# A change to a kernel

A Trainium2 kernel in raw Bass. Each change is traced through the code before it is run; then its result is given, and at the end why.

## The inputs

From the reference program:

~~~python
kernel_name = 'mk_lm_tower_d2_tok_ids256_r4_55a10f'
~~~

The reference program's inputs, by name, type and shape:

~~~text
x: int32 [8, 1024]
L0_tok_emb1: float32 [128, 64]
L0_tok_emb2: float32 [128, 64]
L0_tok_W: float32 [64, 128]
L0_tok_b: float32 [64]
L0_ffn_W1: float32 [64, 256]
L0_ffn_b1: float32 [256]
L0_ffn_Wg: float32 [256, 8]
L0_ffn_bg: float32 [8]
L0_ffn_Wd: float32 [8, 256, 64]
L0_ffn_bd: float32 [8, 64]
L1_attn_w1: float32 [128, 64]
L1_attn_b1: float32 [128]
L1_attn_wd: float32 [128, 1, 5]
L1_attn_bd: float32 [128]
L1_attn_gamma: float32 [128]
L1_attn_beta: float32 [128]
L1_attn_rmean: float32 [128]
L1_attn_rvar: float32 [128]
L1_attn_A: float32 [128]
L1_attn_Bm: float32 [128, 8]
L1_attn_Cm: float32 [128, 8]
L1_attn_Dv: float32 [128]
L1_attn_w2: float32 [64, 128]
L1_attn_b2: float32 [64]
L1_ffn_Wr: float32 [64, 64]
L1_ffn_br: float32 [64]
L1_ffn_W1: float32 [64, 64, 128]
L1_ffn_b1: float32 [64, 128]
L1_ffn_W2: float32 [64, 128, 64]
L1_ffn_b2: float32 [64, 64]
~~~

## The kernel

This version passes the check below. Parts that the changes do not touch are left out, as marked.

~~~python
from contextlib import ExitStack
import concourse.bass as bass
from concourse import mybir
ALU = mybir.AluOpType
ACT = mybir.ActivationFunctionType
AX = mybir.AxisListType.X
F32 = mybir.dt.float32
BF16 = mybir.dt.bfloat16
F16 = mybir.dt.float16
I32 = mybir.dt.int32
U32 = mybir.dt.uint32
P = 128
D = 64
SEQS, SEQ = 8, 1024
T = SEQ // P
HALVES = 2
TH = SEQS * T // HALVES
VOCAB = 128
HID = 256
CH = HID // P
E8 = 8
TAPS = 5
STATE = 8
EX = 64
HID2 = 128
TOP = 2
LN_EPS = 1e-5
BN_EPS = 1e-5
BLOCKS = TH * P * TOP // P + EX
GROUP = 4
GROUPS = BLOCKS // GROUP
IN_RANGE = "an expert is a count of 1 to 64 first blocks at or before a block, less one"
RING = 4
SLOTS = BLOCKS * P
W65 = D + 1
PARTS = 3
EX_BITS = 6
STAGE_E = 16
RSQRT_SEED = 0x5F3759DF
RSQRT_FIT = (1.87634855, -1.25160037, 0.37525265)
def lm_tower(nc, a, out):
    ctx = ExitStack()
    with ctx:
        def sb(name, shape, dt=F32):
            return ctx.enter_context(nc.sbuf_tensor(name, shape, dt))
        def sem(name):
            return ctx.enter_context(nc.semaphore(name))
        idx_dram = nc.dram_tensor("idx_dram", [2, SEQS * SEQ], BF16)
        xs_dram = [nc.dram_tensor(f"xs_dram{h}", [SLOTS, 2 * D], F16) for h in range(HALVES)]
        ys_dram = [nc.dram_tensor(f"ys_dram{h}", [SLOTS, D], F32) for h in range(HALVES)]
        table_parts = sb("table_parts", [VOCAB, 3, 2, D], BF16)
        ffn_w1 = sb("ffn_w1", [P, PARTS, HID], BF16)
        ffn_b1 = sb("ffn_b1", [P, CH])
        ffn_wg = sb("ffn_wg", [P, CH, E8])
# ... lines 55 to 66 left out
        moe_br = sb("moe_br", [P, EX])
        moe_w1 = sb("moe_w1", [P, PARTS, EX, HID2], BF16)
        moe_b1 = sb("moe_b1", [HID2, EX])
        moe_w2 = sb("moe_w2", [HID2, EX, D])
        ident = sb("ident", [P, P])
        ident16 = sb("ident16", [P, P], F16)
        before = sb("before", [P, P], BF16)
        ones = sb("ones", [P, P], BF16)
        iota_p = sb("iota_p", [P, 1])
        iota_e = sb("iota_e", [P, EX])
# ... lines 77 to 115 left out
        def early(rows_, cols, dt=F32):
            v = gst[0:rows_, used[0] // (EX * (TH + 1) // 2), used[0] % (EX * (TH + 1) // 2):][:, 0:cols]
            used[0] += cols
            return v if dt == F32 else v.bitcast(dt)
# ... lines 120 to 156 left out
        wide = [ctx.enter_context(nc.psum_tensor(f"wide{i}", [P, 512], F32)) for i in range(4)]
        trp = [ctx.enter_context(nc.psum_tensor(f"trp{i}", [P, 512], F32)) for i in range(2)]
        outp = [ctx.enter_context(nc.psum_tensor(f"outp{i}", [P, 512], F32)) for i in range(2)]
# ... lines 160 to 180 left out
        LN = ("attention", "experts8", "ssm", "router")
# ... lines 182 to 205 left out
        w1_loaded, w1_split, b2_loaded, split_step = sem("w1_loaded"), sem("w1_split"), sem("b2_loaded"), sem("split_step")
        out_ready, out_stored = sem("out_ready"), sem("out_stored")
        N_TOK_LOADS, N_SETUP_LOADS = 4, 23
        TURNED = (3, 2, 2, 2)
        SJ = 2 * T
        LAST = SEQS - 1
        HALF = T // 2
        def row(v):
            return v.rearrange("(a n) -> a n", a=1)
        def bcast_rows(v, n):
            return row(v).to_broadcast([n, v.shape[0]])
        class Group:
            def __init__(self, i, n):
                self.i, self.n = i, n
            def __add__(self, k):
                return self.n + k if self.i is None else 2 * self.i + (self.n + k)
            def count(self, per, k):
                return self.n * per + k if self.i is None else self.i * (2 * per) + (self.n * per + k)
            def of_parity(self):
                return self.n // 2 + 1 if self.i is None else self.i + (self.n // 2 + 1)
            def tiles(self):
                return slice(self.n * T, (self.n + 1) * T) if self.i is None else bass.ds(self.i * (2 * T) + self.n * T, T)
            def before(self):
                return Group(self.i, self.n - 1)
            def after(self):
                return Group(self.i, self.n + 1)
        def parity(g):
            return g.n % 2
        def turn_bank(k):
            return k % 2
        BATCH = 4
        ZEROS = SLOTS * D // P // (TH * D)
        class Batch:
            def __init__(self, i, n):
                self.i, self.n = i, n
            def __add__(self, k):
                return self.n + k if self.i is None else RING * self.i + (self.n + k)
            def place(self):
                return self.n % RING
            def landed(self, half):
                turns = half * GROUPS // RING + self.n // RING + 1
                return 16 * turns if self.i is None else 16 * self.i + 16 * turns
            def at(self, per=1):
                return (slice(self.n * per, (self.n + 1) * per) if self.i is None else
                        bass.ds(self.i * (RING * per) + self.n * per, per))
        def experts(eng, half, g, groups=1):
            return nc.values_load_multi_w_load_instructions(
                expert[half][0:1, g.at(GROUP) if groups == 1 else slice(g.n * GROUP, (g.n + groups) * GROUP)],
                engines=[eng.engine], min_val=0, max_val=EX - 1, skip_runtime_bounds_check_because=IN_RANGE)[1]
# ... lines 255 to 269 left out
        def alone(eng):
            eng.sem_inc(waits_passed, 1)
        block = ctx.enter_context(nc.Block())
        @block.sync
        def _(sp):
# ... lines 275 to 280 left out
            def load_idx(n):
                sp.dma_start(idx_row[:, :, n % 2 * SEQ:(n % 2 + 1) * SEQ],
                             idx_dram[:, n * SEQ:(n + 1) * SEQ].rearrange("(a k) n -> a k n", a=1).to_broadcast([P, 2, SEQ])
                             ).then_inc(idx_loaded[n % 2], 16)
            def next_idx(n):
                sp.wait_ge(hot_ready, n - 1)
                load_idx(n)
# ... lines 288 to 329 left out
            for half in range(HALVES):
# ... lines 331 to 335 left out
                def load(g):
                    sp.dma_start(xbt[:, g.place(), :], src[g.at()].rearrange("a r d -> (a r) d"),
                                 transpose=True).then_inc(xbt_loaded[g.place()], 16)
                def refill(g):
                    sp.wait_ge(hb_mm, g + (half * GROUPS + 1 - RING))
                    load(g)
                def store(g):
                    sp.wait_ge(yb_ready, g + (half * GROUPS + 3))
                    sp.dma_start(dst[g.at()].rearrange("a p n -> p (a n)"),
                                 yb[:, g.place(), :, :].rearrange("p j d -> p (j d)")).then_inc(yb_stored[g.place()], 16)
# ... lines 346 to 364 left out
        def _(pool):
            pool.memset(ident[:, :], 0.0).then_inc(consts, 1)
            pool.memset(before[:, :], 1.0).then_inc(consts, 1)
            pool.memset(ones[:, :], 1.0).then_inc(consts, 1)
            pool.wait_ge(consts, 3)
            pool.affine_select(out=ident[:, :], in_=ident[:, :], compare_op=ALU.not_equal, fill=1.0,
# ... lines 371 to 373 left out
            pool.iota(iota_p[:, :], [[0, 1]], base=0, channel_multiplier=1,
                      allow_small_or_imprecise_dtypes=True).then_inc(consts, 1)
            pool.iota(iota_e[:, :], [[1, EX]], base=0, channel_multiplier=0,
                      allow_small_or_imprecise_dtypes=True).then_inc(consts, 1)
            pool.iota(rank_e8[:, :], [[-1, E8]], base=E8, channel_multiplier=0,
                      allow_small_or_imprecise_dtypes=True).then_inc(consts, 1)
            pool.wait_ge(consts, 8)
            pool.tensor_copy(ident16[:, :], ident[:, :]).then_inc(consts, 1)
# ... lines 382 to 387 left out
            for c in range(EX // STAGE_E):
                pool.wait_ge(w1_loaded, 32 * (c + 1))
                for part in range(PARTS):
                    dst = moe_w1[:, part, c * STAGE_E:(c + 1) * STAGE_E, :].rearrange("p e n -> p (e n)")
                    pool.tensor_copy(dst, moe_w1f).then_inc(split_step, 1)
                    at += 1
# ... lines 394 to 423 left out
        def _(act):
# ... lines 425 to 436 left out
            def evacuate(q, stage):
                s = parity(q)
                for k in range(TURNED[stage]):
                    act.wait_ge(tr_ready[stage], q.count(TURNED[stage], k + 1))
                    if stage == 0:
                        dst, src = (xt, xt_high, xt_low)[k][s][:, :], trp[turn_bank(k)][:, :].bitcast(F16)
                    else:
                        dst, src = xt[s][:, k * 512:(k + 1) * 512], trp[turn_bank(k)][:, :].bitcast(F16)[:, 0:512]
                    act.activation(dst, src, ACT.Copy).then_inc(xt_ready[stage], 1)
            def tanh(q):
                s = parity(q)
                act.wait_ge(tok_mm, q + 1)
                act.activation(h[s][:, :, :].rearrange("p t d -> p (t d)"), outp[s][:, :], ACT.Tanh).then_inc(tanh_done, 1)
            def exponentials(q, batch, earlier=True):
                for i in range(batch * BATCH, (batch + 1) * BATCH):
                    act.wait_ge(s_ready, q.count(SJ, i + 1))
                    if i == 4 and not earlier:
                        act.wait_ge(wd_ready, CH)
                    if i >= 8 or earlier:
                        act.wait_ge(pv_done, q.count(SJ, i - 7))
                    act.activation(exps[i % 8], wide[i % 4][:, :], ACT.Exp, scale=D ** -0.5,
                                   accum_out=rowsum[:, i // T, i % T:i % T + 1]).then_inc(exp_done, 1)
            def context_sums(q, g):
                s = parity(q)
                if q.i is None and q.n == LAST:
                    act.wait_ge(rows_ready, 1)
                act.wait_ge(pv_done, q.count(SJ, (g + 1) * T))
                act.activation(ctx_t[s][:, g * 512:(g + 1) * 512], outp[s if g == 0 else 1 - s][:, :],
                               ACT.Copy).then_inc(ctx_summed, 1)
            def gelu(q):
                if q.n == 0:
                    act.wait_ge(setup_done, 1)
                    act.wait_ge(bd_loaded, 16 * (2 * CH + T))
                for g in range(2):
                    for c in range(CH):
                        b = g * 2 + c
                        act.wait_ge(h_ready, q.count(4, b + 1))
                        act.activation(ht[:, parity(q), c, g * 512:(g + 1) * 512], wide[b][:, :], ACT.Gelu,
                                       bias=ffn_b1[:, c:c + 1]).then_inc(gelu_done, 1)
            def gate_exp(q):
                s = parity(q)
                act.wait_ge(fd_ready, q + 1)
                act.activation(fe[s][:, :, :], fd[s][:, :, :], ACT.Exp).then_inc(fexp_done, 1)
            def selection(q):
                s = parity(q)
                act.wait_ge(selt_mm, q + 1)
                act.activation(selt[s][:, :], outp[s][0:T * E8, 64:64 + P], ACT.Copy).then_inc(selt_done, 1)
            def silu1(q):
                for g in range(2):
                    act.wait_ge(u_ready, q.count(2, g + 1))
                    act.activation(up[:, parity(q), pad + g * 512:pad + (g + 1) * 512], trp[g][:, :], ACT.Silu,
                                   bias=ssm_col[:, 0:1]).then_inc(silu1_done, 1)
            def silu2(q):
                s = parity(q)
                act.wait_ge(conv_done, q + 1)
                act.activation(ysilu[s], yconv[s], ACT.Silu, bias=ssm_bn[:, 1:2], scale=ssm_bn[:, 0:1]).then_inc(silu2_done, 1)
            def save_rows(q):
                act.activation(xn_all[:, q.tiles(), :], xs[parity(q)][:, :, 1:3, :].rearrange("p t k d -> p t (k d)"),
                               ACT.Copy).then_inc(xn_saved, 1)
            def unit(q, front=True, back=True, pre=True):
                prev = q.before()
                if front:
                    for batch in range(3):
                        exponentials(q, batch, earlier=back)
                if back:
                    evacuate(prev, 2)
                    silu1(prev)
                if front:
                    exponentials(q, 3, earlier=back)
                    context_sums(q, 0)
                    context_sums(q, 1)
                if back:
                    silu2(prev)
                if front:
                    evacuate(q, 1)
                    gelu(q)
                if pre:
                    tanh(q.after())
                if back:
                    evacuate(prev, 3)
                    save_rows(prev)
                if front:
                    gate_exp(q)
                if pre:
                    evacuate(q.after(), 0)
                if front:
                    selection(q)
            def route(half):
                for k in range(4):
                    act.wait_ge(cnt_mm, 4 * half + k + 1)
                    bank = (trp + outp)[k]
                    act.activation(cnt[:, :, 1 + 8 * k:1 + 8 * (k + 1)],
                                   bank[:, :].rearrange("p (t e) -> p e t", e=EX), ACT.Copy).then_inc(cnt_ready, 1)
                act.wait_ge(gdiff_ready, half + 1)
                act.activation(gates[:, half * TH:(half + 1) * TH, 2], gates[:, half * TH:(half + 1) * TH, 2],
                               ACT.Exp).then_inc(gexp_done, 1)
            tanh(Group(None, 0))
            act.wait_ge(setup_t, 5)
            act.activation(ssm_w1f, trp[0][:, 2 * P:3 * P], ACT.Copy).then_inc(setup_c, 1)
            act.activation(moe_b1[:, :], trp[0][:, 3 * P:3 * P + EX], ACT.Copy).then_inc(setup_c, 1)
            act.activation(ssm_w2t[:, :], trp[1][:, 0:D], ACT.Copy).then_inc(setup_c, 1)
            act.wait_ge(w_loaded, 16 * N_SETUP_LOADS)
            act.activation(ssm_bn[:, 2:3], ssm_col[:, 6:7], ACT.Exp).then_inc(decay_ready, 1)
            evacuate(Group(None, 0), 0)
            unit(Group(None, 0), back=False)
            act.wait_ge(zero_stored, 16 * HALVES * ZEROS)
            for n in range(1, LAST):
                unit(Group(None, n))
            route(0)
            unit(Group(None, LAST), pre=False)
            unit(Group(None, SEQS), front=False, pre=False)
            route(1)
            for half in range(HALVES):
                def hidden(g):
                    u = g.place()
                    es = experts(act, half, g)
                    act.wait_ge(hb_mm, g + (half * GROUPS + 1))
                    for j, e in enumerate(es):
                        last = act.activation(hbt[u][:, j * P:(j + 1) * P], wide[u][:, j * P:(j + 1) * P], ACT.Relu,
                                              bias=moe_b1[:, bass.ds(e, 1)])
                    last.then_inc(hb_ready, 1)
                pipeline(act, hidden)
        @block.tensor
        def _(pe):
            pe.wait_ge(consts, 9)
            pe.wait_ge(tok_loaded, 16 * N_TOK_LOADS)
            pe.transpose(trp[0][:, 0:P], emb[:, :], ident[:, :]).then_inc(setup_t, 1)
            pe.transpose(trp[0][:, P:P + D], tok_w[:, :], ident[0:D, 0:D]).then_inc(setup_t, 1)
            pe.wait_ge(setup_c, 2)
            for k in range(2):
                pe.matmul(outp[k][:, 0:D], emb_t[k * D:(k + 1) * D, :], tok_wt[k * D:(k + 1) * D, :],
                          start=True, stop=True).then_inc(table_mm, 1)
            pe.wait_ge(table_ready, 1)
            def transposes(q, stage, after_ssm=True):
                if stage == 1 and after_ssm:
                    pe.wait_ge(silu1_done, q.count(2, 0))
                for k in range(TURNED[stage]):
                    pe.wait_ge(xn_ready[stage], q.count(TURNED[stage], k + 1))
                    if k == 2:
                        pe.wait_ge(xt_ready[stage], q.count(TURNED[stage], 1))
                    alone(pe)
                    first = (1, 0, 2)[k] if stage == 0 else 1
                    for j in range(T if stage == 0 else HALF):
                        t = j if stage == 0 else k * HALF + j
                        rows_ = xs[parity(q)][:, t, first:first + 2, :].rearrange("p k d -> p (k d)")
                        last = pe.transpose(trp[turn_bank(k)][:, :].bitcast(F16)[:, j * P:(j + 1) * P], rows_, ident16[:, :])
                    last.then_inc(tr_ready[stage], 1)
            def xt_there(q, stage, k=None):
                pe.wait_ge(xt_ready[stage], q.count(TURNED[stage], TURNED[stage] if k is None else k + 1))
            def by_parts(out_, weights, moving, weights_move=False):
                for part in range(PARTS):
                    w = weights(part)
                    last = pe.matmul(out_, moving if weights_move else w, w if weights_move else moving,
                                     start=(part == 0), stop=(part == PARTS - 1))
                return last
            def embedding(q):
                s = parity(q)
                pe.wait_ge(hot_ready, q + 1)
                for t in range(T):
                    for k in range(2):
                        for part in range(3):
                            last = pe.matmul(outp[s][:, t * D:(t + 1) * D], hot[s][:, k, t * P:(t + 1) * P],
                                             table_parts[:, part, k, :], start=(k + part == 0), stop=(k + part == 3))
                last.then_inc(tok_mm, 1)
            def scores(q, i, earlier):
                s = parity(q)
                if i >= 4:
                    pe.wait_ge(exp_done, q.count(SJ, i - 3))
                elif earlier:
                    pe.wait_ge(d_done, q.count(T, i - 3))
                m, g = i % T, i // T
                pe.matmul(wide[i % 4][:, :], xt[s][:, m * P:(m + 1) * P], xt_high[s][:, g * 512:(g + 1) * 512],
                          start=True, stop=False)
                pe.matmul(wide[i % 4][:, :], xt[s][:, m * P:(m + 1) * P], xt_low[s][:, g * 512:(g + 1) * 512],
                          start=False, stop=True).then_inc(s_ready, 1)
            def weighted(q, i):
                s = parity(q)
                m, g = i % T, i // T
                half = slice(m % 2 * D, (m % 2 + 1) * D)
                pe.wait_ge(exp_done, q.count(SJ, i + 1))
                pe.matmul(outp[s if g == 0 else 1 - s][half, :], xn[s][:, m, 0:D], exps[i % 8],
                          start=(m < 2), stop=(m >= T - 2)).then_inc(pv_done, 1)
            def attention(q, earlier, back):
                def batch(f, b):
                    for i in range(b * BATCH, (b + 1) * BATCH):
                        f(i)
                def score(i):
                    scores(q, i, earlier)
                def weigh(i):
                    weighted(q, i)
                batch(score, 0)
                batch(score, 1)
                batch(weigh, 0)
                batch(score, 2)
                batch(weigh, 1)
                if back:
                    transposes(q.before(), 2)
                    ssm_in(q.before())
                batch(score, 3)
                batch(weigh, 2)
                batch(weigh, 3)
                context_turned(q, back)
            def context_turned(q, back):
                s = parity(q)
                if q.n == 0:
                    pe.wait_ge(setup_done, 1)
                    pe.wait_ge(bd_loaded, 16 * (2 * CH + T))
                    pe.wait_ge(wd_ready, CH)
                pe.wait_ge(ctx_summed, q.count(2, 2))
                if back:
                    pe.wait_ge(silu1_done, q.count(2, 0))
                for t in range(T):
                    last = pe.matmul(trp[0][:, t * D:(t + 1) * D], ctx_t[s][:, t * P:(t + 1) * P], fold[:, :],
                                     start=True, stop=True)
                last.then_inc(ctx_ready, 1)
            def hidden_layer(q, back):
                s = parity(q)
                transposes(q, 1, back)
                for g in range(2):
                    xt_there(q, 1, g)
                    for c in range(CH):
                        by_parts(wide[g * 2 + c][:, :], lambda part: ffn_w1[:, part, c * P:(c + 1) * P],
                                 xt[s][:, g * 512:(g + 1) * 512]).then_inc(h_ready, 1)
            def gate_logits(q, tiles):
                s = parity(q)
                pe.wait_ge(gelu_done, q.count(4, 4))
                for t in tiles:
                    for c in range(CH):
                        last = pe.matmul(outp[s][:, t * E8:(t + 1) * E8], ht[:, s, c, t * P:(t + 1) * P],
                                         ffn_wg[:, c, :], start=(c == 0), stop=(c == CH - 1), skip_group_check=True)
                if t == T - 1:
                    last.then_inc(flog_ready, 1)
            def expert_layer(q, tiles):
                for t in tiles:
                    if t >= 4:
                        pe.wait_ge(d_done, q.count(T, t - 3))
                    for c in range(CH):
                        last = pe.matmul(wide[t % 4][:, :], ht[:, parity(q), c, t * P:(t + 1) * P],
                                         ffn_wd[:, c, :, :].rearrange("p d e -> p (d e)"), start=(c == 0), stop=(c == CH - 1))
                    last.then_inc(d_ready, 1)
            def selection_turned(q):
                s = parity(q)
                pe.wait_ge(selp_ready, q + 1)
                alone(pe)
                pe.transpose(outp[s][0:T * E8, 64:64 + P], selp[s][:, :, :].rearrange("p t e -> p (t e)"), ident[:, :]).then_inc(selt_mm, 1)
            def expert_biases(q):
                s = parity(q)
                pe.wait_ge(selt_done, q + 1)
                pe.matmul(outp[s][:, :], selt[s][:, :], ffn_bd[:, :, :].rearrange("p t d -> p (t d)"),
                          start=True, stop=True).then_inc(bd_ready, 1)
            def ssm_in(q):
                xt_there(q, 2)
                for g in range(2):
                    by_parts(trp[g][:, :], lambda part: ssm_w1t[:, part, :],
                             xt[parity(q)][:, g * 512:(g + 1) * 512]).then_inc(u_ready, 1)
            def ssm_out(q):
                s = parity(q)
                pe.wait_ge(silu2_done, q + 1)
                for t in range(T):
                    pe.matmul(outp[s][:, t * D:(t + 1) * D], ysilu[s][:, t * P:(t + 1) * P], ssm_w2d[:, :],
                              start=(t == 0), stop=False, skip_group_check=True)
                pe.wait_ge(scan_done, q + 1)
                for t in range(T):
                    last = pe.matmul(outp[s][:, t * D:(t + 1) * D], gst[:, s, t * P:(t + 1) * P], ssm_w2bc[:, :],
                                     start=False, stop=(t == T - 1), skip_group_check=True)
                last.then_inc(mout_ready, 1)
            def router(q, token_rows=False):
                s = parity(q)
                if token_rows:
                    pe.wait_ge(tanh_done, q + 3)
                for t in range(T):
                    if t % HALF == 0:
                        xt_there(q, 3, t // HALF)
                    last = by_parts(outp[s][:, t * EX:(t + 1) * EX], lambda part: moe_wr[:, part, :],
                                    xt[s][:, t * P:(t + 1) * P], weights_move=True)
                last.then_inc(rlog_ready, 1)
            def unit(q, front=True, back=True, pre=True):
                prev = q.before()
                if front:
                    xt_there(q, 0)
                    attention(q, back, back)
                elif back:
                    transposes(prev, 2)
                    ssm_in(prev)
                if back:
                    ssm_out(prev)
                if front:
                    hidden_layer(q, back)
                if pre:
                    if back:
                        pe.wait_ge(mout_read, prev + 1)
                    embedding(q.after())
                if front:
                    gate_logits(q, range(HALF))
                if back:
                    transposes(prev, 3)
                if front:
                    gate_logits(q, range(HALF, T))
                    expert_layer(q, range(1))
                if back:
                    router(prev, pre)
                if front:
                    expert_layer(q, range(1, 4))
                if pre:
                    transposes(q.after(), 0)
                if front:
                    expert_layer(q, range(4, T))
                    selection_turned(q)
                    expert_biases(q)
            def route(half):
                pe.wait_ge(picks_ready, half + 1)
                for k in range(4):
                    for first in range(TOP):
                        last = pe.matmul((trp + outp)[k][:, :], ones[:, :],
                                         pick[first][:, 8 * k:8 * (k + 1), :].rearrange("p t e -> p (t e)"),
                                         start=(first == 0), stop=(first == TOP - 1))
                    last.then_inc(cnt_mm, 1)
                for k in range(4):
                    for first in range(TOP):
                        last = pe.matmul(wide[k][:, :], before[:, :],
                                         pick[first][:, 8 * k:8 * (k + 1), :].rearrange("p t e -> p (t e)"),
                                         start=(first == 0), stop=(first == TOP - 1))
                    last.then_inc(place_mm, 1)
                pe.wait_ge(eb_ready, half + 1)
                pe.matmul(outp[0][0:1, 0:BLOCKS], eb[:, :], ident[:, 0:BLOCKS], start=True, stop=True).then_inc(expert_mm, 1)
            embedding(Group(None, 0))
            pe.wait_ge(w_loaded, 16 * N_SETUP_LOADS)
            pe.transpose(trp[0][:, 2 * P:3 * P], ssm_w1[:, :], ident[:, :]).then_inc(setup_t, 1)
            pe.transpose(trp[1][:, 0:D], ssm_w2[:, :], ident[0:D, 0:D]).then_inc(setup_t, 1)
            pe.transpose(trp[0][:, 3 * P:3 * P + EX], moe_b1r, ident[0:EX, 0:EX]).then_inc(setup_t, 1)
            pe.wait_ge(setup_c, 5)
            transposes(Group(None, 0), 0)
            unit(Group(None, 0), back=False)
            for n in range(1, LAST):
                unit(Group(None, n))
            xt_there(Group(None, LAST), 0)
            route(0)
            pe.wait_ge(expert_ready, 1)
            unit(Group(None, LAST), pre=False)
            unit(Group(None, SEQS), front=False, pre=False)
            route(1)
            pe.wait_ge(expert_ready, HALVES)
            pe.wait_ge(moe_loaded, 16)
            pe.wait_ge(w1_split, EX // STAGE_E)
            def up_projection(half, g, es):
                u = g.place()
                pe.wait_ge(xbt_loaded[u], g.landed(half))
                pe.matmul(trp[0][:, :], ones[:, :], moe_w1[:, 0, 0:GROUP, :].rearrange("p e n -> p (e n)"),
                          start=True, stop=True)
                for j, e in enumerate(es):
                    last = by_parts(wide[u][:, j * P:(j + 1) * P],
                                    lambda part: moe_w1[:, part, bass.ds(e, 1), :].rearrange("p a n -> p (a n)"),
                                    xbt[:, u, j * P:(j + 1) * P])
                last.then_inc(hb_mm, 1)
            def down_projection(half, g, es):
                u, o = g.place(), g.n % 2
                pe.wait_ge(hb_ready, half * GROUPS + g.n + 1)
                pe.wait_ge(yb_ready, half * GROUPS + g.n + 1)
                for j, e in enumerate(es):
                    last = pe.matmul(outp[o][:, j * D:(j + 1) * D], hbt[u][:, j * P:(j + 1) * P],
                                     moe_w2[:, bass.ds(e, 1), :].rearrange("p a n -> p (a n)"), start=True, stop=True)
                last.then_inc(yb_mm, 1)
            for half in range(HALVES):
                behind = None
                for n in range(0, GROUPS, 2):
                    pair = experts(pe, half, Batch(None, n), groups=2)
                    for k in range(2):
                        up_projection(half, Batch(None, n + k), pair[k * GROUP:(k + 1) * GROUP])
                        if behind:
                            down_projection(half, Batch(None, n + k - 2), behind[k * GROUP:(k + 1) * GROUP])
                    behind = pair
                for k in range(2):
                    down_projection(half, Batch(None, GROUPS - 2 + k), behind[k * GROUP:(k + 1) * GROUP])
        @block.vector
        def _(dve):
            at = [0]
            base = [None]
            def step(ins):
                at[0] += 1
                ins.then_inc(dve_step, 1)
                dve.wait_ge(dve_step, at[0] if base[0] is None else base[0] + at[0])
            def all_done():
                dve.wait_ge(dve_step, at[0] if base[0] is None else base[0] + at[0])
            def lagging(ins):
                at[0] += 1
                ins.then_inc(dve_step, 1)
                dve.wait_ge(dve_step, at[0] - 1 if base[0] is None else base[0] + (at[0] - 1))
            def halves(op):
                for k in range(2):
                    lagging(op(slice(k * HALF, (k + 1) * HALF)))
            def looped(n, per, body):
                start = at[0]
                with dve.Fori(0, n) as it:
                    base[0] = it * per
                    body(it)
                    base[0] = None
                assert at[0] - start == per, at[0] - start
                at[0] = start + n * per
            step(dve.memset(ffn_bd[:, :, :], 0.0))
            dve.sem_inc(bd_zero, 1)
            step(dve.memset(zeros, 0.0))
            dve.sem_inc(zero_ready, 1)
            for s in range(2):
                step(dve.memset(xn[s][:, :, D:W65], 1.0))
            dve.wait_ge(ids_loaded, 16)
            step(dve.tensor_scalar(ids_i[:, 0, :], ids[:, :], 7, None, ALU.arith_shift_right))
            step(dve.tensor_scalar(ids_i[:, 1, :], ids[:, :], VOCAB - 1, None, ALU.bitwise_and))
            step(dve.tensor_copy(ids_f[:, 0, :], ids_i[:, 0, :]))
            step(dve.tensor_scalar(ids_f[:, 1, :], ids_f[:, 0, :], 0.0, float(VOCAB), ALU.is_lt, ALU.mult))
            step(dve.tensor_tensor(ids_f[:, 2, :], ids_f[:, 0, :], ids_f[:, 1, :], ALU.add))
            step(dve.tensor_scalar(ids_b[:, 0, :], ids_f[:, 2, :], 0.0, float(VOCAB - 1), ALU.max, ALU.min))
            dve.tensor_copy(ids_b[:, 1, :], ids_i[:, 1, :]).then_inc(ids_ready, 1)
            dve.wait_ge(table_mm, 2)
            step(dve.tensor_copy(table[:, 0, :], outp[0][:, 0:D]))
            step(dve.tensor_tensor(table[:, 1, :], outp[1][:, 0:D], tok_b[:, :], ALU.add))
            for part in range(3):
                step(dve.tensor_copy(table_parts[:, part, :, :], table[:, :, :]))
                if part < 2:
                    step(dve.tensor_tensor(table[:, :, :], table[:, :, :], table_parts[:, part, :, :], ALU.subtract))
            dve.sem_inc(table_ready, 1)
            def remaining_setup():
                dve.wait_ge(w_loaded, 16 * N_SETUP_LOADS)
                dve.memset(ssm_bn[:, 3:4], -0.5).then_inc(bn_var, 1)
                dve.tensor_scalar(ssm_bn[:, 4:5], ssm_col[:, 5:6], BN_EPS, None, ALU.add).then_inc(bn_var, 1)
                dve.wait_ge(bn_rstd, 1)
                step(dve.tensor_tensor(ssm_bn[:, 0:1], ssm_bn[:, 5:6], ssm_col[:, 2:3], ALU.mult))
                step(dve.tensor_tensor(ssm_bn[:, 4:5], ssm_col[:, 1:2], ssm_col[:, 4:5], ALU.subtract))
                step(dve.tensor_tensor(ssm_bn[:, 4:5], ssm_bn[:, 4:5], ssm_bn[:, 0:1], ALU.mult))
                step(dve.tensor_tensor(ssm_bn[:, 1:2], ssm_bn[:, 4:5], ssm_col[:, 3:4], ALU.add))
                step(dve.tensor_tensor(ssm_bc[:, 0, :], ssm_bc[:, 0, :], ssm_bc[:, 1, :], ALU.mult))
                step(dve.tensor_reduce(ssm_bn[:, 3:4], ssm_bc[:, 0, :], AX, ALU.add))
                dve.wait_ge(setup_c, 5)
                step(dve.tensor_scalar(ssm_w2bc[:, :], ssm_w2t[:, :], ssm_bn[:, 3:4], None, ALU.mult))
                step(dve.tensor_scalar(ssm_w2d[:, :], ssm_w2t[:, :], ssm_col[:, 7:8], None, ALU.mult))
                for src, parts in ((ffn_w1f, ffn_w1), (ssm_w1f, ssm_w1t), (moe_wrf, moe_wr)):
                    for part in range(PARTS):
                        step(dve.tensor_copy(parts[:, part, :], src))
                        if part < PARTS - 1:
                            step(dve.tensor_tensor(src, src, parts[:, part, :], ALU.subtract))
                dve.wait_ge(decay_ready, 1)
                dve.wait_ge(consts, 9)
                step(dve.tensor_tensor(fold[:, :], ident[:, 0:D], ident[:, D:P], ALU.add))
                dve.sem_inc(setup_done, 2)
            def bc(ap, shape):
                return ap.to_broadcast(shape)
            SH = [P, T, D]
            def layernorm(src, s):
                alone(dve)
                step(dve.tensor_reduce(stat[:, 0, :], src, AX, ALU.add))
                halves(lambda t: dve.scalar_tensor_tensor(xc[:, t, :], bc(stat[:, 0, t].unsqueeze(2), [P, HALF, D]), -1.0 / D,
                                                          src[:, t, :], ALU.mult, ALU.add))
                halves(lambda t: dve.tensor_tensor(xn[s][:, t, 0:D], xc[:, t, :], xc[:, t, :], ALU.mult))
                halves(lambda t: dve.tensor_reduce(stat[:, 1, t], xn[s][:, t, 0:D], AX, ALU.add))
                all_done()
                step(dve.tensor_scalar(stat[:, 1, :], stat[:, 1, :], 1.0 / D, LN_EPS, ALU.mult, ALU.add))
                x, y, t_, v = (stat[:, k, :] for k in (1, 2, 3, 5))
                step(dve.tensor_scalar(y.bitcast(I32), x.bitcast(I32), -0.5, float(RSQRT_SEED), ALU.mult, ALU.add))
                step(dve.tensor_tensor(t_, y, y, ALU.mult))
                step(dve.tensor_tensor(t_, t_, x, ALU.mult))
                step(dve.tensor_scalar(v, t_, RSQRT_FIT[2], RSQRT_FIT[1], ALU.mult, ALU.add))
                step(dve.tensor_tensor(v, v, t_, ALU.mult))
                step(dve.scalar_tensor_tensor(y, v, RSQRT_FIT[0], y, ALU.add, ALU.mult))
                step(dve.scalar_tensor_tensor(t_, y, -0.5, y, ALU.mult, ALU.mult))
                step(dve.tensor_tensor(t_, t_, x, ALU.mult))
                step(dve.scalar_tensor_tensor(y, t_, 1.5, y, ALU.add, ALU.mult))
                halves(lambda t: dve.tensor_tensor(xn[s][:, t, 0:D], xc[:, t, :],
                                                   bc(stat[:, 2, t].unsqueeze(2), [P, HALF, D]), ALU.mult))
            def split(stage, s):
                halves(lambda t: dve.tensor_copy(xs[s][:, t, 1, :], xn[s][:, t, 0:D]))
                halves(lambda t: dve.tensor_tensor(xs[s][:, t, 2, :], xn[s][:, t, 0:D], xs[s][:, t, 1, :], ALU.subtract))
                if stage > 0:
                    dve.sem_inc(xn_ready[stage], 1)
                all_done()
                dve.sem_inc(xn_ready[stage], 1)
                if stage == 0:
                    step(dve.tensor_copy(xs[s][:, :, 0, :], xs[s][:, :, 1, :]))
                    dve.sem_inc(xn_ready[stage], 1)
                    step(dve.tensor_copy(xs[s][:, :, 3, :], xs[s][:, :, 2, :]))
                    dve.sem_inc(xn_ready[stage], 1)
            def context(q):
                s = parity(q)
                dve.wait_ge(ctx_ready, q + 1)
                step(dve.tensor_tensor(stat[:, 4, :], rowsum[:, 0, :], rowsum[:, 1, :], ALU.add))
                step(dve.reciprocal(stat[:, 4, :], stat[:, 4, :]))
                step(dve.tensor_tensor(xc[:, :, :], trp[0][:, :].rearrange("p (t d) -> p t d", d=D),
                                       bc(stat[:, 4, :].unsqueeze(2), SH), ALU.mult))
                step(dve.tensor_tensor(h[s][:, :, :], h[s][:, :, :], xc[:, :, :], ALU.add))
            G = [P, T, E8]
            def gate_maximum(q):
                s = parity(q)
                dve.wait_ge(flog_ready, q + 1)
                lo = outp[s][:, 0:T * E8].rearrange("p (t e) -> p t e", e=E8)
                step(dve.tensor_tensor(gate[:, 0, :, :], lo, bc(ffn_bg[:, :].unsqueeze(1), G), ALU.add))
                step(dve.tensor_reduce(gate1[:, 0, :], gate[:, 0, :, :], AX, ALU.max))
                step(dve.tensor_tensor(fd[s][:, :, :], gate[:, 0, :, :], bc(gate1[:, 0, :].unsqueeze(2), G), ALU.subtract))
                dve.sem_inc(fd_ready, 1)
            def gate_choice(q):
                s = parity(q)
                step(dve.tensor_scalar(gate[:, 1, :, :], fd[s][:, :, :], 0.0, None, ALU.is_equal))
                step(dve.tensor_tensor(gate[:, 1, :, :], gate[:, 1, :, :], bc(rank_e8[:, :].unsqueeze(1), G), ALU.mult))
                step(dve.tensor_reduce(gate1[:, 1, :], gate[:, 1, :, :], AX, ALU.max))
                step(dve.tensor_tensor(gate[:, 2, :, :], gate[:, 1, :, :], bc(gate1[:, 1, :].unsqueeze(2), G), ALU.is_equal))
                dve.wait_ge(fexp_done, q + 1)
                step(dve.tensor_reduce(gate1[:, 2, :], fe[s][:, :, :], AX, ALU.add))
                step(dve.reciprocal(gate1[:, 3, :], gate1[:, 2, :]))
                step(dve.tensor_tensor(selp[s][:, :, :], gate[:, 2, :, :], bc(gate1[:, 3, :].unsqueeze(2), G), ALU.mult))
                dve.sem_inc(selp_ready, 1)
            def select(q, tiles):
                s = parity(q)
                def product(t):
                    dve.wait_ge(d_ready, q.count(T, t + 1))
                    return dve.tensor_tensor(dtmp[s][:, t % 2, :, :], wide[t % 4][:, :].rearrange("p (d e) -> p d e", d=D),
                                             bc(selp[s][:, t, :].unsqueeze(1), [P, D, E8]), ALU.mult)
                def total(t):
                    return dve.tensor_reduce(acc[:, t, :], dtmp[s][:, t % 2, :, :], AX, ALU.add)
# ... lines 952 to 959 left out
            def add_experts(q):
                s = parity(q)
                step(dve.tensor_tensor(h[s][:, :, :], h[s][:, :, :], acc[:, :, :], ALU.add))
                dve.wait_ge(bd_ready, q + 1)
                step(dve.tensor_tensor(h[s][:, :, :], outp[s][:, :].rearrange("p (t d) -> p t d", d=D), h[s][:, :, :], ALU.add))
            def convolution(q):
                s = parity(q)
                dve.wait_ge(silu1_done, q.count(2, 2))
                for k in range(TAPS):
                    for c in range(0, SEQ, 512):
                        dst, src, tap = yconv[s][:, c:c + 512], up[:, s, c + k:c + k + 512], ssm_taps[:, k:k + 1]
                        lagging(dve.tensor_scalar(dst, src, tap, None, ALU.mult) if k == 0 else
                                dve.scalar_tensor_tensor(dst, src, tap, dst, ALU.mult, ALU.add))
                all_done()
                dve.sem_inc(conv_done, 1)
            def scan(q):
                s = parity(q)
                dve.wait_ge(silu2_done, q + 1)
                step(dve.tensor_tensor_scan(gst[:, s, 0:SEQ], bc(ssm_bn[:, 2:3], [P, SEQ]), ysilu[s], 0.0, ALU.mult, ALU.add))
                dve.sem_inc(scan_done, 1)
            def add_ssm(q):
                s = parity(q)
                dve.wait_ge(mout_ready, q + 1)
                if q.n * T == TH:
                    dve.wait_ge(split_step, EX // STAGE_E * (2 * PARTS - 1))
                step(dve.tensor_tensor(h[s][:, :, :], outp[s][:, :].rearrange("p (t d) -> p t d", d=D), h[s][:, :, :], ALU.add))
                step(dve.tensor_tensor(h_all[:, q.tiles(), :], h[s][:, :, :], bc(ssm_b2[:, :].unsqueeze(1), SH), ALU.add))
                dve.sem_inc(mout_read, 1)
                layernorm(h_all[:, q.tiles(), :], s)
                split(3, s)
            def logits(q):
                s = parity(q)
                dve.wait_ge(rlog_ready, q + 1)
                step(dve.tensor_tensor(lg[s][:, :, :], outp[s][:, :].rearrange("p (t e) -> p t e", e=EX),
                                       bc(moe_br[:, :].unsqueeze(1), [P, T, EX]), ALU.add))
            def top_two(q):
                s = parity(q)
                alone(dve)
                for t in range(T):
                    last = dve.max(v8[s][:, t, :], lg[s][:, t, :])
                step(last)
                alone(dve)
                for t in range(T):
                    last = dve.max_index(i8[s][:, t, :], v8[s][:, t, :], lg[s][:, t, :])
                step(last)
                step(dve.tensor_copy(top_val[:, q.tiles(), :], v8[s][:, :, 0:TOP]))
                step(dve.tensor_copy(top_idx[:, q.tiles(), :], i8[s][:, :, 0:TOP]))
            def one_hot(q):
                s = parity(q)
                dve.wait_ge(idx_loaded[s], q.of_parity() * 16)
                step(dve.tensor_scalar(hot[s][:, :, :], idx_row[:, :, s * SEQ:(s + 1) * SEQ], iota_p[:, 0:1], None, ALU.is_equal))
                dve.sem_inc(hot_ready, 1)
            def first_rows(q):
                s = parity(q)
                dve.wait_ge(tanh_done, q + 1)
                layernorm(h[s][:, :, :], s)
                if q.n > 1:
                    dve.wait_ge(tr_ready[3], TURNED[3] * (q.n - 1))
                    dve.wait_ge(xn_saved, q.n - 1)
                split(0, s)
            def unit(q, front=True, back=True, pre=True):
                prev, s = q.before(), parity(q)
                if back:
                    layernorm(h[1 - s][:, :, :], 1 - s)
                    split(2, 1 - s)
                if back and 0 < prev.n != LAST - 1:
                    top_two(prev.before())
                if back:
                    convolution(prev)
                if front:
                    context(q)
                if back:
                    scan(prev)
                if pre:
                    one_hot(q.after())
                if front:
                    layernorm(h[s][:, :, :], s)
                    split(1, s)
                if back:
                    add_ssm(prev)
                if pre:
                    first_rows(q.after())
                if front:
                    gate_maximum(q)
                if back:
                    logits(prev)
                if front:
                    gate_choice(q)
                    select(q, range(T))
                    add_experts(q)
                if back and prev.n in (LAST - 2, LAST):
                    top_two(prev)
            def route(half):
                tiles = slice(half * TH, (half + 1) * TH)
                OH = [P, TH, EX]
# ... lines 1055 to 1075 left out
                for k in range(4):
                    dve.wait_ge(place_mm, 4 * half + k + 1)
                    step(dve.tensor_tensor(place[:, 8 * k:8 * (k + 1), :], wide[k][:, :].rearrange("p (t e) -> p t e", e=EX),
                                           cum[:, :, 8 * k:8 * (k + 1)].rearrange("p e t -> p t e"), ALU.add))
                dve.wait_ge(expert_mm, half + 1)
# ... lines 1081 to 1112 left out
            unit(Group(None, LAST), pre=False)
            unit(Group(None, SEQS), front=False, pre=False)
            route(1)
            for u in range(RING):
# ... lines 1117 to 1120 left out
                def results(g):
                    u, o = g.place(), g.n % 2
                    es = experts(dve, half, g)
                    dve.wait_ge(yb_mm, g + (half * GROUPS + 1))
                    dve.wait_ge(yb_stored[u], g.landed(half))
                    for j, e in enumerate(es):
                        last = dve.tensor_tensor(yb[:, u, j, :], outp[o][:, j * D:(j + 1) * D],
                                                 moe_b2[:, bass.ds(e, 1), :].rearrange("p a n -> p (a n)"), ALU.add)
                    last.then_inc(yb_ready, 1)
# ... lines 1130 to 1139 left out
def kernel(**inputs):
# ... lines 1141 to 1146 left out
    for name, v in inputs.items():
        v = _np.ascontiguousarray(v)
        arrays[f"in_{name}"] = v
        handles[name] = nc.dram_tensor(f"in_{name}", v.shape, _mybir.dt.from_np(v.dtype), kind="ExternalInput").ap()
    result = nc.dram_tensor("out_0", (SEQS, SEQ, D), F32, kind="ExternalOutput").ap()
# ... lines 1152 to 1155 left out
~~~

## The check

Each version is built for the chip and then run in the instruction-level simulator with its race detector on. The run must end, and the outputs must be finite and agree with the reference within bounds. A version can fail by a data race, a semaphore race, a deadlock, NaN or inf, wrong values, a read of memory that it has not written, or a refusal by the build. The simulator fills memory that was never written with NaN and refuses most reads of bytes that still belong to an earlier tile.

## Change 1, to the kernel above

~~~diff
--- before.py
+++ after.py
@@ -689,17 +689,28 @@
                 for g in range(2):
                     by_parts(trp[g][:, :], lambda part: ssm_w1t[:, part, :],
                              xt[parity(q)][:, g * 512:(g + 1) * 512]).then_inc(u_ready, 1)
-            def ssm_out(q):
-                s = parity(q)
+            def keep_warm(n):
+                for _ in range(n):
+                    pe.matmul(wide[0][:, :], ones[:, :], moe_w1[:, 0, 0:4, :].rearrange("p e n -> p (e n)"), start=True, stop=True)
+            def ssm_out(q, warm):
+                s = parity(q)
+                if warm:
+                    keep_warm(3)
                 pe.wait_ge(silu2_done, q + 1)
                 for t in range(T):
                     pe.matmul(outp[s][:, t * D:(t + 1) * D], ysilu[s][:, t * P:(t + 1) * P], ssm_w2d[:, :],
                               start=(t == 0), stop=False, skip_group_check=True)
+                if warm:
+                    keep_warm(6)
                 pe.wait_ge(scan_done, q + 1)
                 for t in range(T):
+                    if warm and t == HALF:
+                        keep_warm(2)
                     last = pe.matmul(outp[s][:, t * D:(t + 1) * D], gst[:, s, t * P:(t + 1) * P], ssm_w2bc[:, :],
                                      start=False, stop=(t == T - 1), skip_group_check=True)
                 last.then_inc(mout_ready, 1)
+                if warm:
+                    keep_warm(12)
             def router(q, token_rows=False):
                 s = parity(q)
                 if token_rows:
@@ -719,7 +730,7 @@
                     transposes(prev, 2)
                     ssm_in(prev)
                 if back:
-                    ssm_out(prev)
+                    ssm_out(prev, front and q.n > 1)
                 if front:
                     hidden_layer(q, back)
                 if pre:
@@ -728,15 +739,16 @@
                     embedding(q.after())
                 if front:
                     gate_logits(q, range(HALF))
+                    expert_layer(q, range(1))
                 if back:
                     transposes(prev, 3)
                 if front:
                     gate_logits(q, range(HALF, T))
-                    expert_layer(q, range(1))
+                    expert_layer(q, range(1, 2))
                 if back:
                     router(prev, pre)
                 if front:
-                    expert_layer(q, range(1, 4))
+                    expert_layer(q, range(2, 4))
                 if pre:
                     transposes(q.after(), 0)
                 if front:
~~~

### Trace

1. The hunks in order, without judgement.
 - Hunk 1 adds `keep_warm(n)`: n matmuls into PSUM `wide[0][:, :]`, stationary `ones`, moving `moe_w1[:, 0, 0:4, :]` (BF16, 4 x 128 = 512 columns), with no wait and no increment.
 - `ssm_out` gains `warm`: 3 of them before the `silu2_done` wait, 6 before the `scan_done` wait, 2 in the middle of the second matmul loop at t = 4, and 12 after `mout_ready`.
 - Hunk 2 passes `front and q.n > 1`, so units 2 to 7 are warm and unit 8 (`front=False`) is not.
 - Hunk 3 moves `expert_layer` tile 0 ahead of `transposes(prev, 3)` and tile 1 ahead of `router`. It touches `wide[0]`, `wide[1]` and `d_ready`.

2. Operand legality. `ones` is [128, 128] BF16 and the moving operand is BF16. `moe_w1` is `[P, PARTS, EX, HID2]`, so part 0, experts 0 to 3 form one contiguous run of 512 elements. The output is 512 fp32 on 128 partitions, which is 2 KiB: the Trainium skill's PSUM page limits a matmul to one bank, and this fills exactly one. `up_projection` issues the same operand form into `trp[0]`. The build has nothing to refuse here.

3. Is `wide[0]` free of ScalarE readers at the first `keep_warm(3)`? In `attention`, wide[0] receives scores 0, 4, 8 and 12, each read by an `Exp`. The last batch of `weighted` runs `pe.wait_ge(exp_done, q.count(SJ, i + 1))` with i up to 15; for unit 2 that is 2*16 + 16 = 48. All sixteen exponentials of the unit have finished before `ssm_out`. That wait closes the question for the middle trip and the last one (unit 7: 128).

4. Does a DVE reader of `wide[0]` remain? `select` of the previous unit reads tiles 0 and 4 from it. `scores` with `earlier` waits `d_done` at `q.count(T, i - 3)`: for i = 0..3 in unit 2 this is 13 to 16. The count is cumulative over 8 tiles per unit, so 13 covers tile 4 of unit 1, the last user of bank 0. Before unit 7 comes `route(0)`, whose `place` additions read wide[0..3]; PE then holds at `pe.wait_ge(expert_ready, 1)`, and DVE issues those additions, each under `step`, before its own `expert_mm` wait. PE's route matmul into `outp[0]` and that wait stand before the unit. No reader is left over.

5. Do the warm matmuls destroy the open accumulation in `outp[s]`? The group opens with `start=(t == 0)` and closes at `stop=(t == T - 1)`, with 6 and 2 warm matmuls between. By the Trainium skill's PSUM page, a `first_mm` matmul clears the bits of its own bank only. `wide[0]` and `outp[s]` are separate 2 KiB tensors, each a full bank, so the partial sums survive. After the final 12, `hidden_layer` writes wide[0] from the same engine with its own `start`, and PSUM writes land in issue order there. Values are unharmed.

6. The moved `expert_layer(q, range(1))`. It reads `ht` tile 0 and overwrites `wide[0]`, which GELU read. `gate_logits(q, range(HALF))` just before it waits `gelu_done` at `q.count(4, 4)`: all four GELU reads and writes are done. Tile 1 uses wide[1], under the same wait. Neither has t >= 4, so no `d_done` wait moves. Increments of `d_ready` still come as tiles 0, 1, 2, 3, so `product(t)` meets the right one.

7. Could the move deadlock? Tile 0 now precedes `transposes(prev, 3)`, which waits `xn_ready[3]`. Tile 0 needs only GELU and `ffn_wd`, with `wd_ready` already awaited in `context_turned` of unit 0. Nothing ahead of it newly depends on DVE. The warm matmuls contain no wait either. No cycle is added.

8. Who writes `moe_w1[:, 0, 0:4, :]` before unit 2 reads it? Pool: `dst = moe_w1[:, part, c * STAGE_E:(c + 1) * STAGE_E, :]`, with `pool.tensor_copy(dst, moe_w1f).then_inc(split_step, 1)`. For c = 0, part = 0, `dst` spans experts 0 to 15, so it includes all 512 columns read. It starts after `pool.wait_ge(w1_loaded, 32)`, a DMA completion, not before PE's early work.

9. Which wait puts PE after that copy? The direct one is `pe.wait_ge(w1_split, EX // STAGE_E)`, value 4, placed after `route(1)`, past all the units. `keep_warm` has none. PE's earlier waits that may lead directly to Pool are `consts` at 9, reached by `ident16`, which is issued before the split, and `wd_ready`, whose incrementing line is left out.

10. Is there an indirect route through DVE? `add_ssm` waits `split_step` at 4 * 5 = 20, but only if `q.n * T == TH`, that is prev.n = 4, in unit 5. It precedes the `mout_read` increment there, which PE awaits in `pe.wait_ge(mout_read, prev + 1)` after `ssm_out` of that unit. So the printed chain covers warm matmuls from unit 6 on. Units 2, 3, 4 and 5 issue 23 each before it.

11. Is there a route through ACT or the index loads? From unit 1 on, ACT's waits in `unit` name `s_ready`, `pv_done`, `h_ready` and similar, produced by PE and DVE. `zero_stored` is waited before unit 1, but its issuer is not printed. `one_hot` waits `idx_loaded`, fed by `next_idx` on the sync queue. If the left-out sync lines wait on `split_step` between index loads, PE would inherit an order through `hot_ready`. Those lines (288 to 329) are not printed and carry no weight either way. The guard `q.n > 1` itself is a Python unit number: it delays the read but orders nothing.

12. What does the unordered pair give? Pool writes SBUF and PE reads it on independent queues, and the Trainium skill's overview says engines synchronise only through semaphores. The warm product is never read, so stale or NaN weights would not reach the output; wrong values are out. If the copy had not yet run, the read would also touch unwritten bytes, but the missing order exists on every schedule.

13. Weighing. The `wide[0]` writes, the accumulation and the moved tiles close on named waits. The read of `moe_w1` in units 2 to 5 has no printed wait behind Pool's first copy, while the code's own readers wait on `w1_split`. The forecast is a data race on `moe_w1`, first met at `keep_warm(3)` of unit 2. The doubt is that the left-out sync or Pool lines may carry the order by an indirect chain.

Verdict before the run: it fails with a data race (chance of passing: 40 in 100).

### Result

The version failed with a data race.

~~~text
RaceCondition: Single-core race (core 0)
READ(moe_w1) without proper synchronization with prior op WRITE(moe_w1) which is Pool instruction #18, but this READ is only synchronized with Pool instructions through #17.
Prior Instruction I-386 :  PL TensorCopy wait:S[w1_loaded]>=32 out=[dt.bfloat16@moe_w1_set:[[24576, 128], [1, 2048]]] in=[dt.float32@h_all_set+2048:[[4096, 128], [1, 2048]]]  update:S[split_step]++1
Current Instruction I-3070 :  PE Matmult out=[dt.float32@wide0_set:[[512, 128], [1, 512]]] in=[dt.bfloat16@moe_w1_set:[[24576, 128], [1, 512]], dt.bfloat16@ones_set:[[128, 128], [1, 128]]] start_tensor_calc=True stop_tensor_calc=True tile_size=(128, 128) tile_position=(0, 0) 
~~~

## Trying a fix

Steps 8 to 10 found it: I-386 is Pool's first copy into `moe_w1`, Pool instruction #18; I-3070 is a matmul of `keep_warm`, ordered only through #17. The repair needs a 512-column BF16 operand already ordered before PE; `ffn_w1` is one, behind `setup_done`.

~~~diff
--- before.py
+++ after.py
@@ -692,5 +692,5 @@
             def keep_warm(n):
                 for _ in range(n):
-                    pe.matmul(wide[0][:, :], ones[:, :], moe_w1[:, 0, 0:4, :].rearrange("p e n -> p (e n)"), start=True, stop=True)
+                    pe.matmul(wide[0][:, :], ones[:, :], ffn_w1[:, 0:2, :].rearrange("p k n -> p (k n)"), start=True, stop=True)
             def ssm_out(q, warm):
                 s = parity(q)
~~~

DVE writes all parts of `ffn_w1` in `remaining_setup`, each under `step`, before `setup_done`; PE waits for that in unit 0, and `hidden_layer` already reads them. Parts 0 and 1 give 2 x 256 = 512 columns, so the output still fills one bank. All 23 warm matmuls per warm unit use this helper. No wait or count is added, hence no new deadlock. The remaining risk is a hidden race on `wide[0]`, which the trace's waits make small. Chance of passing: 90 in 100.

The patched version passed the check.

The run confirms that the race on `moe_w1` is gone, and the check found no second fault behind it; the patched version was not run on a chip. The patch cures the fault: every warm matmul now reads columns already ordered before PE, with no wait added. It gives up nothing of the change, whose 23 warm matmuls per warm unit and moved tiles remain. All of them share `keep_warm`, so no other place needs mending.

## Why change 1 failed

The rule comes from the message: PE must be ordered after the prior write it names, and a read counts even when its product is discarded. Before the change the only printed PE reader of these weights was `up_projection`, protected by `pe.wait_ge(w1_split, EX // STAGE_E)`.

On a chip (not run) the engines are also unsynchronised without a semaphore, by the Trainium skill's overview. By the code the output would not suffer: nothing reads the warm product, and `hidden_layer` overwrites `wide[0]` with `start` true.

The trace in hindsight. The forecast was right. Steps 8 and 9 decided it and hold. The result settles the doubt of steps 9 and 11: no left-out line orders PE behind Pool's first copy at the first read reported. The clearing of `wide[0]` in step 4 leans partly on left-out increments of `d_done` and `expert_ready`; the patched version keeps those writes and passed, which bears it out.

To carry over. When filler matmuls borrow a resident tensor as operand, find the semaphore that its existing readers on that engine wait on, and check that this wait, or another chain of waits that leads back to the same write, precedes the new read, even if the product is discarded.
